# A change to a kernel

A Trainium2 kernel in raw Bass. Each change is traced through the code before it is run; then its result is given, and at the end why.

## The inputs

From the reference program:

~~~python
kernel_name = 'mk_decoder_preln_d1_seqx_r4_f2b62f'
~~~

The reference program's inputs, by name, type and shape:

~~~text
x: float32 [16, 128, 512]
ctx_2048: float32 [16, 128, 512]
mask_BxS2_ik0: int32 [16, 128]
L0_attn_time_maa_x: float32 [1, 1, 512]
L0_attn_time_maa_w: float32 [1, 1, 512]
L0_attn_time_maa_k: float32 [1, 1, 512]
L0_attn_time_maa_v: float32 [1, 1, 512]
L0_attn_time_maa_r: float32 [1, 1, 512]
L0_attn_time_maa_g: float32 [1, 1, 512]
L0_attn_time_maa_w1: float32 [512, 160]
L0_attn_time_maa_w2: float32 [5, 32, 512]
L0_attn_time_decay: float32 [1, 1, 512]
L0_attn_time_decay_w1: float32 [512, 64]
L0_attn_time_decay_w2: float32 [64, 512]
L0_attn_time_faaaa: float32 [8, 64]
L0_attn_W_r: float32 [512, 512]
L0_attn_W_k: float32 [512, 512]
L0_attn_W_v: float32 [512, 512]
L0_attn_W_g: float32 [512, 512]
L0_attn_W_o: float32 [512, 512]
L0_attn_ln_gamma: float32 [512]
L0_attn_ln_beta: float32 [512]
L0_xattn_Wq: float32 [512, 512]
L0_xattn_bq: float32 [512]
L0_xattn_Wk: float32 [512, 512]
L0_xattn_bk: float32 [512]
L0_xattn_Wv: float32 [512, 512]
L0_xattn_bv: float32 [512]
L0_xattn_Wo: float32 [512, 512]
L0_xattn_bo: float32 [512]
L0_xattn_ln_gamma: float32 [512]
L0_xattn_ln_beta: float32 [512]
L0_xattn_residual_scale: float32 []
L0_ffn_w1: float32 [2048, 512]
L0_ffn_b1: float32 [2048]
L0_ffn_w2: float32 [512, 2048]
L0_ffn_b2: float32 [512]
~~~

## The kernel

This version passes the check below. Parts that the changes do not touch are left out, as marked.

~~~python
from contextlib import ExitStack
import numpy as np
import concourse.bass as bass
from concourse import mybir
F32 = mybir.dt.float32
F32R = mybir.dt.float32r
BF16 = mybir.dt.bfloat16
I32 = mybir.dt.int32
I16 = mybir.dt.int16
ALU = mybir.AluOpType
ACT = mybir.ActivationFunctionType
AX_X = mybir.AxisListType.X
B, T, C = 16, 128, 512
P = 128
NC = C // P
PAIRS = B // 2
H, N = 8, 64
D_MIX, D_DECAY = 32, 64
MIX_ROWS = 3 * D_MIX + 2
LEVELS = [1, 2, 4, 8, 16, 32, 64]
XH, XD = 16, 32
FF = 2048
NF = FF // P
HALF = T // 2
EPS_LN = 1e-5
EPS_WKV = 1e-5 * 8.0 ** 2
LIMIT = 50.0 * float(np.sqrt(XD))
MAGIC = 1.5 * 2.0 ** 23
OFFSET = 16384.0
BYTES = {F32: 4, F32R: 4, I32: 4, BF16: 2}
def reached(item, first):
    return not isinstance(item, int) or item >= first
def wide(ap, shape):
    return ap.to_broadcast(shape)
def product(pe, out, w, x, first, last):
    (wh, wl), (xh, xl) = w, x
    pe.matmul(out, wh, xl, start=first, stop=False)
    pe.matmul(out, wl, xh, start=False, stop=False)
    return pe.matmul(out, wh, xh, start=False, stop=last)
class Space:
    def __init__(self, nc, at):
        self.nc, self.at, self.spots = nc, at, {}
    def put(self, name, shape, dt=F32):
        self.spots[name] = self.at
        t = self.nc.alloc_sbuf_tensor_at(name, shape, dt, offset=self.at)
        self.at += -(-int(np.prod(shape[1:])) * BYTES[dt] // 32) * 32
        return t
    def over(self, name, shape, dt, spot, skip=0):
        return self.nc.alloc_sbuf_tensor_at(name, shape, dt, offset=self.spots[spot] + skip)
def rwkv_parts(nc, a, x_out, persist, space, psum, ctx, late, semaphores):
    sb = space.put
    def sem(name):
        semaphores.append(ctx.enter_context(nc.semaphore("r_" + name)))
        return semaphores[-1]
    def kept(name):
# ... lines 56 to 62 stand in the diff
    PY = sb("PY", [P, NC, 2 * T])
    S = sb("S", [P, NC, 2 * T])
# ... lines 65 to 71 stand in the diff
    beta = sb("beta", [P, NC])
    spare = sb("spare", [P, 9])
    dg = sb("dg", [P, 2 * H])
    sm = sb("sm", [P, 3, 2 * H])
    maa = sb("maa", [P, NC])
    tdec = sb("tdec", [P, NC])
    stf = sb("stf", [P, 2, 6])
    mvf = sb("mvf", [P, 2, 2])
    vef = sb("vef", [P, 2])
    rsf = sb("rsf", [P, 2])
    shf = sb("shift_r", [P, 2])
    w2s = sb("w2s", [MIX_ROWS, 5, C], F32R)
    stack = sb("stack", [MIX_ROWS, 5, 2 * T], F32R)
    a4 = sb("a4", [P, 2 * T])
    sb("free", [P, 4 * T])
    xx = sb("xx", [P, NC, 2 * T])
    xnT = sb("xnT", [P, NC, 2, T + 1])
    xt = sb("xt", [P, 2, C])
    w1 = sb("w1", [P, NC, 5 * D_MIX])
    wd1 = sb("wd1", [P, NC, D_DECAY])
    wch = sb("wch", [P, FF // 4])
    xf = [sb(f"xf{s}", [P, NC, 2 * T]) for s in range(2)]
    for n in "kvg":
# ... lines 95 to 97 left out
    vmean = aw[1][:, 0:NC * H]
# ... lines 99 to 101 left out
    X2, L = (psum["S"][:, n:n + 2, :].rearrange("p j c -> p (j c)") for n in (0, 2))
# ... lines 103 to 123 left out
    A_wide = sem("A_wide")
# ... lines 125 to 128 left out
    g_stacked = sem("g_stacked")
    w2_in = sem("w2_in")
    w2_hi, w2_lo = sem("w2_hi"), sem("w2_lo")
    w2_stacked = kept("w2_stacked")
    ones_ready = sem("ones_ready")
    m_done = sem("m_done")
    mix_ready = sem("mix_ready")
    xf_ready = sem("xf_ready")
    hi_ready = sem("hi_ready")
    lo_ready = sem("lo_ready")
    wd1_done = sem("wd1_done")
    aw_ready = sem("aw_ready")
    wd2_done = sem("wd2_done")
    ew_ready = sem("ew_ready")
    decay_ready = sem("decay_ready")
    g_done, k_done, v_done, r_done = (sem(f"{n}_done") for n in "gkvr")
    g_tanh = sem("g_tanh")
    g_ready, k_ready, v_ready, r_ready = (sem(f"{n}_ready") for n in "gkvr")
    rk_ready = sem("rk_ready")
    bonus_done = sem("bonus_done")
    bonus_ready = sem("bonus_ready")
    level_half = sem("level_half")
    R_up = sem("R_up")
    K_up = sem("K_up")
    D_up = sem("D_up")
    A_part = sem("A_part")
    y_done = sem("y_done")
    bonus_v = sem("bonus_v")
    y_ready = sem("y_ready")
    v_sums = sem("v_sums")
    v_means = sem("v_means")
    v_centered = sem("v_centered")
    y_squared = sem("y_squared")
    y_sums = sem("y_sums")
    y_var = sem("y_var")
    y_rstd = sem("y_rstd")
    y_scaled = sem("y_scaled")
    z_affine = sem("z_affine")
    z_gated = sem("z_gated")
    y_turned = sem("y_turned")
    zh_ready = sem("zh_ready")
    zl_ready = sem("zl_ready")
    o_done = sem("o_done")
    xr_in = sem("xr_in")
    x1_ready = sem("x1_ready")
    x1_out = sem("x1_out")
    wch_in = sem("wch_in")
    wch_used = sem("wch_used")
# ... lines 177 to 183 stand in the diff
    w2_pieces = ((PY[:, :, :].rearrange("p k t -> p (k t)"), half["v"][0], half["r"][0], 0, 2),
                 (y[:, :, :].rearrange("p b c -> p (b c)"), half["v"][1], half["r"][1], 2, 4),
                 (S[:, :, :].rearrange("p k t -> p (k t)"), half["g"][0], half["g"][1], 4, 5))
    stage = {"k": A_flat, "r": K_flat, "v": A_flat, "g": raw_g[:, :, :].rearrange("p k c -> p (k c)"), "o": A_flat}
    split_order = "krvgo"
    STEPS = len(LEVELS)
    def chunks(t):
        return t.rearrange("p (k c) -> p k c", k=NC)
    def D_all(i):
        at = 2 * NC * T * (i % 2)
        return D[:, at:at + (2 * NC * T >> i)]
    def level_D(i, side):
        return D_all(i).rearrange("p (n two) -> p n two", two=2)[:, :, side]
    def tokens(t, i, side):
# ... lines 198 to 207 stand in the diff
        return t[:, :, :].rearrange("p k (b t) -> p (k b) t", b=2)
    def last_projections(p, q):
        return p is None and q == PAIRS - 1
    def last_levels(q, r):
        return q is None and r == PAIRS - 1
    def run(step):
        for s in range(PAIRS + 3):
            step(*(s - d if 0 <= s - d < PAIRS else None for d in range(4)))
    def sync(sp, x, ffn, done):
        sp.dma_start(xt[:, :, :], x_v[0]).then_inc(x_in, 16)
        sp.dma_start(mhalf[:, :], a["mhalf"]).then_inc(mhalf_in, 16)
        sp.dma_start(ident[:, :], a["ident"]).then_inc(ident_in, 16)
        for raw, _, _, j0, j1 in w2_pieces:
            piece = raw[0:D_MIX, 0:C * (j1 - j0)].rearrange("d (j c) -> d j c", c=C)
            sp.dma_start(piece, a["w2"].rearrange("(j d) c -> d j c", d=D_MIX)[:, j0:j1, :]).then_inc(w2_in, 16)
            sp.dma_start(raw[D_MIX:D_MIX + 1, 0:C * (j1 - j0)].rearrange("d (j c) -> d j c", c=C),
                         a["maar"].rearrange("(d j) c -> d j c", d=1)[:, j0:j1, :]).then_inc(w2_in, 16)
        sp.dma_start(maa[:, :], a["maa"]).then_inc(cload, 16)
        sp.dma_start(w1[:, :, :], a["w1"].rearrange("(k p) f -> p k f", p=P)).then_inc(cload, 16)
        sp.dma_start(wd1[:, :, :], a["wd1"].rearrange("(k p) f -> p k f", p=P)).then_inc(cload_late, 16)
        sp.dma_start(wd2[0:D_DECAY, :], a["wd2"]).then_inc(cload_late, 16)
        sp.dma_start(wd2[D_DECAY:2 * D_DECAY, :], a["wd2"]).then_inc(cload_late, 16)
        sp.dma_start(tdec[:, :], a["tdec"]).then_inc(cload_late, 16)
        sp.dma_start(masks[:, :, :], a["masks"]).then_inc(cload_late, 16)
# ... lines 232 to 234 left out
        def load_part(p, part):
            if p > 0 or part > 0:
                sp.wait_ge(wch_used, 4 * p + part)
            sp.dma_start(wch[:, :], a["wff"][p, :, FF // 4 * part:FF // 4 * (part + 1)]).then_inc(wch_in, 16)
        def step(n, p, q, r):
# ... lines 240 to 242 left out
            if last_projections(p, q):
# ... lines 244 to 248 left out
                x["first"]()
# ... lines 250 to 287 left out
        x["run"](ffn, done)
    def gpsimd(pool, x, ffn):
        for n in "kr":
            pool.dma_start(chunks(stage[n]), weights_v[n]).then_inc(wload[n], 16)
        def step(n, p, q, r):
            if r is not None:
                pool.wait_ge(bonus_ready, r + 1)
                pool.wait_ge(v_ready, r + 1)
                pool.tensor_tensor(PY[:, :, :].rearrange("p k t -> p (k t)").rearrange("p (g n) -> p g n", n=N),
                                   V[:, :, :].rearrange("p b (h n) -> p (b h) n", n=N),
                                   wide(dg[:, :].unsqueeze(2), [P, 2 * H, N]), ALU.mult).then_inc(bonus_v, 1)
                pool.wait_ge(y_var, r + 1)
                pool.tensor_tensor(sm[:, 2, :], sm[:, 1, :], mhalf[:, 0:2 * H], ALU.pow).then_inc(y_rstd, 1)
            if p == 0:
                for i, (_, high, _, j0, j1) in enumerate(w2_pieces):
                    pool.wait_ge(w2_hi, i + 1)
                    rows = high[0:D_MIX, :, :].rearrange("d k t -> d (k t)")[:, 0:C * (j1 - j0)]
                    for at in (0, D_MIX):
                        pool.dma_start(w2s[at:at + D_MIX, j0:j1, :].rearrange("d j c -> d (j c)"), rows).then_inc(w2_stacked, 16)
                    pool.dma_start(w2s[3 * D_MIX + 1:MIX_ROWS, j0:j1, :].rearrange("d j c -> d (j c)"),
                                   high[D_MIX:D_MIX + 1, :, :].rearrange("d k t -> d (k t)")[:, 0:C * (j1 - j0)]).then_inc(w2_stacked, 16)
                for i, (_, _, low, j0, j1) in enumerate(w2_pieces):
# ... lines 310 to 322 left out
    def scalar(act, x, ffn):
        def split_weight(n):
# ... lines 325 to 327 left out
            act.activation(W[n][0][:, :, :], chunks(stage[n]), ACT.Copy).then_inc(wsplit_hi, 1)
        def abs_sum(p, part):
            act.wait_ge(wch_in, 64 * p + 16 * (part + 1))
            at = 4 * p + part
            act.activation(wch[:, :], wch[:, :], ACT.Abs, accum_out=persist["abs_sum"][:, at:at + 1]).then_inc(wch_used, 1)
        def stack_rows(j, at):
            act.activation(stack[at:at + D_MIX, j, :], a4[D_MIX * j:D_MIX * j + D_MIX, :], ACT.Copy).then_inc(stacked, 1)
# ... lines 335 to 341 left out
            for j in range(4):
                stack_rows(j, 0)
        def stack_second(p):
            for j in range(4):
                stack_rows(j, 2 * D_MIX)
        def stack_last(p):
            act.wait_ge(a1_done, p + 1)
            act.wait_ge(stacked, 8 * (p + 1))
            act.wait_ge(a_lo, 4 * p + 1)
            for quarter in range(4):
                act.activation(a4[0:D_MIX, HALF * quarter:HALF * quarter + HALF],
                               X1[D_MIX * quarter:D_MIX * quarter + D_MIX, 2 * T:2 * T + HALF], ACT.Tanh).then_inc(a_tanh, 1)
            act.wait_ge(a_tanh, 5 * (p + 1))
            for at in (0, 2 * D_MIX):
                act.activation(stack[at:at + D_MIX, 4, :], a4[0:D_MIX, :], ACT.Copy).then_inc(g_stacked, 1)
        def hi(p, j):
            n = "wkvgr"[j]
            act.wait_ge(xf_ready, 5 * p + j + 1)
            if p > 0:
                act.wait_ge({"k": k_done, "v": v_done, "g": g_done, "r": r_done}[n], p)
            if n == "r":
                if p > 1:
                    act.wait_ge(o_done, p - 1)
# ... lines 365 to 377 stand in the diff
            f, s_, t_ = p is not None, q is not None, r is not None
            if s_:
                hi(q, 4)
            if t_:
                act.wait_ge(bonus_done, r + 1)
                if r > 0:
                    act.wait_ge(bonus_v, r)
                act.activation(dg[:, :], L[:, 0:2 * H], ACT.Copy).then_inc(bonus_ready, 1)
            if last_levels(q, r):
                x["high_ctx"](0)
                x["high_x"](0)
                act.wait_ge(v_done, PAIRS)
                x["split_weight"]("v")
                act.wait_ge(g_done, PAIRS)
                x["split_weight"]("o")
            if f:
                act.wait_ge(xn_turned, p + 1)
                if p > 0:
                    act.wait_ge(xf_ready, 5 * p)
                else:
                    act.wait_ge(zeroed, 1)
                act.activation(xn_now(), X1[:, :].rearrange("p (g t) -> p g t", t=T), ACT.Copy).then_inc(xnT_ready, 1)
                if first:
                    for i, (raw, high, _, j0, j1) in enumerate(w2_pieces):
                        act.wait_ge(w2_in, 6 * 16)
                        act.activation(high[0:D_MIX + 1, :, :].rearrange("d k t -> d (k t)")[:, 0:C * (j1 - j0)],
                                       raw[0:D_MIX + 1, 0:C * (j1 - j0)], ACT.Copy).then_inc(w2_hi, 1)
# ... lines 405 to 407 left out
            if s_:
# ... lines 409 to 411 left out
                elif q > 1:
                    act.wait_ge(level_half, 2 * STEPS * (q - 1))
                    act.wait_ge(K_up, 12 * (q - 1))
                act.activation(K[:, q % 2, :], X0[:, :], ACT.Copy).then_inc(k_ready, 1)
# ... lines 416 to 419 left out
            if f:
                stack_second(p)
                stack_last(p)
                if first:
# ... lines 424 to 442 left out
            if s_:
                act.wait_ge(r_done, q + 1)
                if q > 0:
                    act.wait_ge(level_half, 2 * STEPS * q)
                act.activation(R[:, :, :].rearrange("p g t -> p (g t)"), X1[:, :], ACT.Copy).then_inc(r_ready, 1)
# ... lines 448 to 452 left out
            if f:
# ... lines 454 to 456 left out
                act.activation(aw[p % 2][:, :], L[:, 0:T], ACT.Tanh).then_inc(aw_ready, 1)
            if s_:
# ... lines 459 to 465 left out
                for k in range(NC):
                    act.activation(D[:, 2 * T * k:2 * T * (k + 1)].rearrange("p (b t) -> p b t", b=2),
                                   X2[:, :].rearrange("p (b k t) -> p k b t", b=2, k=NC)[:, k, :, :], ACT.Exp,
# ... lines 469 to 471 left out
            if s_:
# ... lines 473 to 476 left out
                act.activation(V[:, :, :].rearrange("p b c -> p (b c)"), X0[:, :], ACT.Copy).then_inc(v_ready, 1)
            if t_:
# ... lines 479 to 483 left out
                for k in range(NC):
                    act.activation(z[:, k, :], X2[:, 2 * T * k:2 * T * (k + 1)], ACT.Identity,
# ... lines 486 to 488 left out
            if t_:
# ... lines 490 to 493 left out
                act.activation(half["r"][0][:, :, :], z, ACT.Copy).then_inc(zh_ready, 1)
# ... lines 495 to 511 left out
            if first:
# ... lines 513 to 520 left out
    def tensor(pe, x, ffn):
        def turn(out, in_):
            return pe.transpose(out, in_, ident[:, :])
        def mix(p, j, ps):
            if j == 0:
                if p == 0:
                    pe.wait_ge(w2_stacked, 12 * 16)
                    pe.wait_ge(ones_ready, 1)
                pe.wait_ge(stacked, 8 * p + 5)
                pe.wait_ge(a_lo, 4 * p + 1)
            elif j == 1:
                pe.wait_ge(stacked, 8 * (p + 1))
                pe.wait_ge(a_lo, 4 * (p + 1))
            elif j == 3:
                pe.wait_ge(g_stacked, 3 * (p + 1))
            at = (0, 1, 2, 4, 3)[j]
            for k in range(NC):
                mm = pe.matmul(ps[:, 2 * T * k:2 * T * (k + 1)], w2s[:, at, P * k:P * k + P], stack[:, at, :], start=True, stop=True)
            mm.then_inc(m_done, 1)
        def channel_major(n, ps, m):
            xh, xl = half[n]
            for k in range(NC):
                mm = product(pe, ps[:, 2 * T * m:2 * T * (m + 1)],
                             (W[n][0][:, k, P * m:P * m + P], W[n][1][:, k, P * m:P * m + P]),
                             (xh[:, k, :], xl[:, k, :]), k == 0, k == NC - 1)
            return mm
        def token_major(n, xs, ps, b):
            xh, xl = xs
            for k in range(NC):
                mm = product(pe, ps[:, C * b:C * b + C],
# ... lines 551 to 562 stand in the diff
                pe.wait_ge(k_ready, r + 1)
                pe.wait_ge(r_ready, r + 1)
                pe.wait_ge(bonus_ready, r + 1)
            if i == 1:
                if r > 0:
                    pe.wait_ge(x1_ready, r)
# ... lines 569 to 575 stand in the diff
                    pe.wait_ge(K_up, 12 * r + 2 * i - 1 + part)
# ... lines 577 to 585 stand in the diff
            if t_:
                if r == 0:
                    pe.wait_ge(setup, 5)
                pe.wait_ge(rk_ready, r + 1)
# ... lines 590 to 596 stand in the diff
                                       start=True, stop=True)
                mm.then_inc(bonus_done, 1)
            if f:
                pe.wait_ge(xn_ready, 2 * (p + 1))
                if p > 0:
                    pe.wait_ge(mix_ready, 5 * p)
                for k in range(NC):
                    for b in range(2):
                        mm = turn(X1[:, (2 * k + b) * T:(2 * k + b + 1) * T], xt[:, b, P * k:P * k + P])
                mm.then_inc(xn_turned, 1)
            if s_:
                if q == 0:
                    pe.wait_ge(wsplit_lo, 1)
                else:
                    pe.wait_ge(g_ready, q)
                pe.wait_ge(lo_ready, 4 * q + 1)
                pe.wait_ge(mix_ready, 5 * q + 3)
                channel_major("k", X0, 0)
            last = last_levels(q, r)
            if t_:
                level(r, 0)
            if s_:
                channel_major("k", X0, 1)
# ... lines 620 to 662 left out
            if f:
                pe.wait_ge(a_tanh, 5 * p + 1)
                for k in range(NC):
                    for quarter in range(4):
                        mm = pe.matmul(X1[D_MIX * quarter:D_MIX * quarter + D_MIX, 2 * T:2 * T + HALF], w1[:, k, 4 * D_MIX:5 * D_MIX],
                                       xf[0][:, k, HALF * quarter:HALF * quarter + HALF], start=k == 0, stop=k == NC - 1)
                mm.then_inc(a1_done, 1)
            if t_:
                level(r, 6)
            if last:
                x["k_chunk"](0, 0)
            if f:
                if p == 0:
                    pe.wait_ge(cload_late, 8 * 16)
                if s_:
                    pe.wait_ge(k_ready, q + 1)
                mix(p, 0, X0)
            if s_:
                if f:
                    pe.wait_ge(a_tanh, 5 * (p + 1))
                channel_major("r", X1, 0)
            if f:
                pe.wait_ge(mix_ready, 5 * p + 1)
# ... lines 686 to 692 stand in the diff
                channel_major("r", X1, 1).then_inc(r_done, 1)
            if t_:
                values(1).then_inc(y_done, 1)
            if last:
                x["k_chunk"](0, 1)
                x["k_chunk"](0, 2)
                x["k_chunk"](0, 3)
                x["sum_weights"]()
                x["project_bv"]()
                x["v_rows"](0, 0)
            if f:
                pe.wait_ge(xf_ready, 5 * p + 1)
                for k in range(NC):
                    for b in range(2):
                        mm = pe.matmul(L[D_DECAY * b:D_DECAY * b + D_DECAY, 0:T], wd1[:, k, :],
                                       xf[1][:, k, T * b:T * b + T], start=k == 0, stop=k == NC - 1)
                mm.then_inc(wd1_done, 1)
                pe.wait_ge(mix_ready, 5 * p + 2)
                mix(p, 2, X0)
            if s_:
                pe.wait_ge(aw_ready, q + 1)
                if t_:
                    pe.wait_ge(y_ready, r + 1)
                for k in range(NC):
                    for b in range(2):
                        rows = slice(D_DECAY * b, D_DECAY * b + D_DECAY)
                        mm = pe.matmul(X2[:, C * b + T * k:C * b + T * k + T], wd2[rows, P * k:P * k + P], aw[q % 2][rows, :], start=True, stop=True)
                mm.then_inc(wd2_done, 1)
# ... lines 721 to 735 left out
            if t_:
# ... lines 737 to 739 left out
                for k in range(NC):
                    for b in range(2):
                        mm = turn(X2[:, (2 * k + b) * T:(2 * k + b + 1) * T], y[:, b, P * k:P * k + P])
# ... lines 743 to 757 left out
            if t_:
# ... lines 759 to 761 left out
                for b in range(2):
                    mm = token_major("o", half["r"], X2, b)
# ... lines 764 to 768 left out
    def vector(dve, x, ffn):
# ... lines 770 to 799 left out
                    maa[:, k:k + 1], xnT[:, k, :, 1:T + 1], ALU.mult, ALU.add).then_inc(xxx_ready, 1)
        def mix(p, j):
            dve.wait_ge(m_done, 5 * p + j + 1)
            if j == 0:
                if p > 0:
                    dve.wait_ge(hi_ready, 4 * p)
            elif j == 1:
                dve.wait_ge(a1_done, p + 1)
            elif j == 2:
                dve.wait_ge(wd1_done, p + 1)
            else:
                dve.wait_ge(hi_ready, 4 * p + j - 2)
                dve.wait_ge(lo_ready, 4 * p + j - 2)
            ps = (X0, X0, X0, X1, X1)[j]
            dve.tensor_tensor(xf[(j + 1) % 2][:, :, :].rearrange("p k t -> p (k t)"), ps[:, :],
                              xx[:, :, :].rearrange("p k t -> p (k t)"), ALU.mult).then_inc(mix_ready, 1)
        def xf_sum(p, j):
            dve.wait_ge(mix_ready, 5 * p + j + 1)
            out = xf[(j + 1) % 2]
            dve.tensor_tensor(eights(out), eights(out), xn_now(), ALU.add).then_inc(xf_ready, 1)
        def lo(p, j):
            dve.wait_ge(hi_ready, 4 * p + j)
            xh, xl = half["wkvgr"[j]]
# ... lines 823 to 837 stand in the diff
                dve.wait_ge(level_half, 2 * (STEPS * r + i) + part + 1)
                if i == 0:
                    dve.wait_ge(decay_ready, r + 1)
                    dve.wait_ge(rk_ready, r + 1)
                else:
                    dve.wait_ge(R_up, 12 * r + 2 * i)
                    dve.wait_ge(D_up, 5 * r + i)
                    dve.wait_ge(K_up, 12 * r + 2 * i)
                groups = slice(NC * part, NC * (part + 1))
                right = R[:, groups, :].rearrange("p g (n two m) -> p (g n) two m", two=2, m=m)[:, :, 1, :]
                count = NC * T // (2 * m)
                decay = level_D(i, 0)[:, count * part:count * (part + 1)]
                dve.tensor_tensor(right, right, wide(decay.unsqueeze(2), right.shape), ALU.mult).then_inc(R_up, 1)
                left = K[:, r % 2, NC * T * part:NC * T * (part + 1)].rearrange("p (n two m) -> p n two m", two=2, m=m)[:, :, 0, :]
                late = level_D(i, 1)[:, count * part:count * (part + 1)]
                dve.tensor_tensor(left, left, wide(late.unsqueeze(2), left.shape), ALU.mult).then_inc(K_up, 1)
            if i < 5:
                dve.tensor_tensor(D_all(i + 1), level_D(i, 0), level_D(i, 1), ALU.mult).then_inc(D_up, 1)
                if i > 0:
                    dve.wait_ge(A_part, 5 * r + i)
                elif r > 0:
                    dve.wait_ge(y_done, r)
                if i > 0:
                    absorb(i)
                accept(i)
        heads = [P, 2 * H, N]
        def by_head(t):
            return t[:, :, :].rearrange("p b (h n) -> p (b h) n", n=N)
        def y_front(r):
# ... lines 867 to 870 left out
            dve.tensor_tensor(y[:, :, :].rearrange("p b c -> p (b c)"), X2[:, :], PY[:, :, :].rearrange("p k t -> p (k t)"), ALU.add).then_inc(y_ready, 1)
        def rk(q):
            dve.wait_ge(r_ready, q + 1)
            dve.wait_ge(k_ready, q + 1)
            dve.tensor_tensor(PY[:, :, :].rearrange("p k t -> p (k t)"), X1[:, :], K[:, q % 2, :], ALU.mult).then_inc(rk_ready, 1)
# ... lines 876 to 884 left out
        def y_stats(r):
            dve.wait_ge(y_squared, r + 1)
            dve.tensor_reduce(sm[:, 0, :], ysq.rearrange("p b (h n) -> p (b h) n", n=N), AX_X, ALU.add).then_inc(y_sums, 1)
            dve.wait_ge(y_sums, r + 1)
            dve.tensor_scalar(sm[:, 1, :], sm[:, 0, :], 1.0 / N, EPS_WKV, ALU.mult, ALU.add).then_inc(y_var, 1)
        def y_scale(r):
            dve.wait_ge(y_rstd, r + 1)
            dve.tensor_tensor(by_head(y), by_head(y), wide(sm[:, 2, :].unsqueeze(2), heads), ALU.mult).then_inc(y_scaled, 1)
# ... lines 893 to 896 left out
        def center_v():
            per_head = stage["v"].rearrange("p (g n) -> p g n", n=N)
# ... lines 899 to 901 left out
            dve.tensor_scalar(vmean, vmean, 1.0 / N, None, ALU.mult).then_inc(v_means, 1)
            dve.wait_ge(v_means, 1)
            dve.tensor_tensor(per_head, per_head, wide(vmean.unsqueeze(2), [P, NC * H, N]), ALU.subtract).then_inc(v_centered, 1)
        def prepare():
            dve.wait_ge(cload_late, 8 * 16)
            dve.wait_ge(setup, 1)
            for par in range(2):
                dve.tensor_copy(usel[N * par:N * par + N, :, par], bonus[N * par:N * par + N, :]).then_inc(setup, 1)
            dve.tensor_scalar(gamma[:, :], gamma[:, :], 0.5, None, ALU.mult).then_inc(setup, 1)
            dve.tensor_scalar(beta[:, :], beta[:, :], 0.5, None, ALU.mult).then_inc(setup, 1)
        def step(n, p, q, r):
            first = p == 0
# ... lines 914 to 934 left out
            if f:
                maa_x(p)
                if first:
                    for i, (raw, high, low, j0, j1) in enumerate(w2_pieces):
                        dve.wait_ge(w2_hi, i + 1)
                        cut = slice(0, C * (j1 - j0))
# ... lines 941 to 943 left out
                    dve.tensor_scalar(stack[3 * D_MIX:MIX_ROWS, :, :].rearrange("d j t -> d (j t)"),
                                      wide(ident[3 * D_MIX:MIX_ROWS, 0:1], [2, 5 * 2 * T]), 0.0, 1.0, ALU.mult, ALU.add).then_inc(ones_ready, 1)
# ... lines 946 to 950 left out
            if first:
                split_weight("k")
            if first:
# ... lines 954 to 1012 left out
            if q == 0:
                split_weight("o")
                dve.wait_ge(wsplit_lo, 5)
                dve.memset(A_flat, 0.0).then_inc(zeroed, 1)
# ... lines 1017 to 1028 left out
            if first:
                split_weight("r")
            if t_:
# ... lines 1032 to 1034 left out
                dve.tensor_tensor(flat, flat, X2[:, :], ALU.add).then_inc(x1_ready, 1)
# ... lines 1036 to 1042 left out
def cross_parts(nc, a, x_out, persist, space, psum, ctx, semaphores):
    over = space.over
    small = Space(nc, space.spots["w1"] + 4 * NC * 2 * T)
    sb = small.put
    def sem(name):
        semaphores.append(ctx.enter_context(nc.semaphore("c_" + name)))
        return semaphores[-1]
# ... lines 1050 to 1066 left out
    K = over("Kx", [P, NC, 2 * T], F32, "xgh")
    V = over("Vx", [P, 2, C], F32, "xgl")
    wq = over("wq", [P, PAIRS, FF], BF16, "R")
    o = over("o", [P, NC, 2, T], F32, "R", 8 * FF * 2)
    rec = over("rec", [P, 2, C], F32, "R", 9 * FF * 2)
# ... lines 1072 to 1080 left out
    keep = sb("keep", [P, B], I32)
# ... lines 1082 to 1144 left out
    def sync(sp):
# ... lines 1146 to 1149 left out
        def first():
# ... lines 1151 to 1189 left out
        def finish(f, done):
            for n in range(2, 4):
                step(*(n - s if n >= s else None for s in range(4)))
            for semaphore in done:
# ... lines 1194 to 1203 left out
            f["rows"]()
# ... lines 1205 to 1218 left out
        return {"first": first, "load_weight": load_weight, "constants": constants, "bias_rows": bias_rows, "early": early, "run": finish}
# ... lines 1220 to 1243 left out
    def scalar(act):
        def split_weight(n):
            act.wait_ge(wload[n], 16)
            act.activation(W[n][0][:, :, :], chunks(stage[n]), ACT.Copy).then_inc(wsplit_hi, 1)
        def attend(q, b):
            act.wait_ge(clipped, 2 * q + b + 1)
            e = E[b][:, :, :, :].rearrange("p j k t -> p (j k t)")
            act.activation(e, e, ACT.Exp, scale=float(1.0 / np.sqrt(XD))).then_inc(exps, 1)
        def add_bias(p, ps, bias, out, done, ready):
            act.wait_ge(done, p + 1)
            if reached(p, 1):
                act.wait_ge(scores_done, 2 * p)
            for k in range(NC):
                act.activation(out[:, k, :], ps[:, 2 * T * k:2 * T * (k + 1)], ACT.Identity, bias=bias[:, k:k + 1]).then_inc(ready, 1)
        def high_ctx(p):
# ... lines 1259 to 1261 left out
            act.activation(flat(cs[0]), flat(ct), ACT.Copy).then_inc(ch_ready, 1)
        def high_x(p):
            act.wait_ge(x_turned, p + 1)
            act.activation(flat(xs[0]), PFb[:, :], ACT.Copy).then_inc(xh_ready, 1)
# ... lines 1266 to 1269 left out
        def bias_k(p):
            add_bias(p, PFb, bk, K, k_done, k_ready)
# ... lines 1272 to 1275 left out
        def bias_high():
            act.wait_ge(bias_sum, 1)
            act.activation(bias2[:, :], brow[:, :], ACT.Copy).then_inc(bias_hi, 1)
        def copy_v(p):
# ... lines 1280 to 1282 left out
            act.activation(flat(V), PFa[:, :], ACT.Copy).then_inc(v_ready, 1)
        def copy_delta(r):
# ... lines 1285 to 1287 left out
            act.activation(d[:, :, :], S[:, 0:2, :], ACT.Copy).then_inc(delta, 1)
        def high_out(q):
# ... lines 1290 to 1292 left out
            act.activation(flat(os_[0]), o[:, :, :, :].rearrange("p k b t -> p (k b t)"), ACT.Copy).then_inc(oh_ready, 1)
# ... lines 1294 to 1343 left out
    def tensor(pe):
        def turn(ps, src, signal):
            for k in range(NC):
                for b in range(2):
                    mm = pe.transpose(ps[:, (2 * k + b) * T:(2 * k + b + 1) * T], src[:, b, P * k:P * k + P], ident[:, :])
            mm.then_inc(signal, 1)
        def channel_major(n, x, ps, m, k):
            xh, xl = x
            return product(pe, ps[:, 2 * T * m:2 * T * (m + 1)],
                           (W[n][0][:, k, P * m:P * m + P], W[n][1][:, k, P * m:P * m + P]),
                           (xh[:, k, :], xl[:, k, :]), k == 0, k == NC - 1)
        def add_row(ps):
            pe.matmul(ps, ones2[:, :], bias2[:, :], start=True, stop=False)
# ... lines 1357 to 1362 left out
        def token_major(n, x, ps, b, k, first):
            xh, xl = x
            return product(pe, ps, (xh[:, k, T * b:T * b + T], xl[:, k, T * b:T * b + T]),
                           (W[n][0][:, k, :], W[n][1][:, k, :]), first, k == NC - 1)
        def out_high(ps, b):
            for k in range(NC):
                high = os_[0][:, k, T * b:T * b + T]
                pe.matmul(ps, high, W["o"][1][:, k, :], start=False, stop=False)
                pe.matmul(ps, high, W["o"][0][:, k, :], start=False, stop=False)
        def out_low(ps, b):
            for k in range(NC):
                mm = pe.matmul(ps, os_[1][:, k, T * b:T * b + T], W["o"][0][:, k, :], start=False, stop=k == NC - 1)
# ... lines 1375 to 1387 left out
        def scores(q, b):
# ... lines 1389 to 1395 left out
            for k in range(NC):
                for j in range(4):
                    rows = slice(XD * j, XD * j + XD)
                    mm = pe.matmul(S[:, j, T * k:T * k + T], K[rows, k, T * b:T * b + T], Q[rows, k, T * b:T * b + T],
                                   start=True, stop=True)
            mm.then_inc(scores_done, 1)
        def weigh(q, b):
# ... lines 1403 to 1406 left out
            for k in range(NC):
                for j in range(4):
                    channels = slice(P * k + XD * j, P * k + XD * j + XD)
                    pe.matmul(S[XD * j:XD * j + XD, 2 * b, T * k:T * k + T], V[:, b, channels], E[b][:, j, k, :], start=True, stop=True)
# ... lines 1411 to 1505 left out
    def vector(dve):
# ... lines 1507 to 1524 left out
        def low(p, halves, ps, hi, ready):
            dve.wait_ge(hi, p + 1)
            dve.tensor_tensor(flat(halves[1]), ps, flat(halves[0]).bitcast(F32), ALU.subtract).then_inc(ready, 1)
# ... lines 1528 to 1558 left out
        def last_gain(r):
            dve.wait_ge(d_norm, 2 * (r + 1))
            dve.tensor_tensor(d[:, :, :], d[:, :, :], wide(lng[:, :].unsqueeze(1), [P, 2, C]), ALU.mult).then_inc(d_affine, 1)
        def last_shift(r):
            dve.wait_ge(d_affine, 2 * r + 1)
            dve.tensor_tensor(d[:, :, :], d[:, :, :], wide(lnb[:, :].unsqueeze(1), [P, 2, C]), ALU.add).then_inc(d_affine, 1)
# ... lines 1565 to 1575 left out
        def prepare():
# ... lines 1577 to 1584 left out
            for at in (0, XD):
                dve.tensor_copy(bvw[:, :, at:at + 1], bvc[:, :].unsqueeze(2)).then_inc(bv_wide, 1)
            dve.tensor_scalar(ones2[:, :], wide(mhalf[:, 0:1], [P, T]), -2.0, None, ALU.mult).then_inc(bias_lo, 1)
# ... lines 1588 to 1623 left out
        def lower_bias():
            dve.wait_ge(bias_hi, 1)
            rows = slice(XD, XD + 1)
            dve.tensor_tensor(bias2[rows, :], brow[rows, :], bias2[rows, :].bitcast(F32), ALU.subtract).then_inc(bias_lo, 1)
        def bounds():
# ... lines 1629 to 1632 left out
            for w in range(2):
                for side in range(2):
                    at = PAIRS * side + 4 * w
                    dve.tensor_scalar(persist["bounds"][:, at:at + 4], wide(ws[:, w:w + 1], [P, 4]), 0.5 - side, None, ALU.mult).then_inc(setup, 1)
# ... lines 1637 to 1668 left out
def ffn_parts(nc, a, x_out, persist, space, psum, ctx):
    def sem(name):
        return ctx.enter_context(nc.semaphore("f_" + name))
    sb = Space(nc, space.spots["Wkh"]).put
# ... lines 1673 to 1681 left out
    sb = Space(nc, space.spots["xkh"]).put
# ... lines 1683 to 1685 left out
    sb = Space(nc, space.spots["xnT"]).put
# ... lines 1687 to 1701 left out
    S = psum["S"]
# ... lines 1703 to 1723 left out
    def low_half(t, at, n):
        return t[:, at:at + n].bitcast(BF16).rearrange("p (c two) -> p c two", two=2)[:, :, 0]
# ... lines 1726 to 1729 left out
    def sync(sp):
# ... lines 1731 to 1735 left out
        def rows():
# ... lines 1737 to 1757 left out
        return {"open": open_early, "rows": rows, "step": lambda n: step(*turns(n)), "rest": rest}
    def gpsimd(pool):
        def front(f):
# ... lines 1761 to 1770 left out
            for i in range(3):
# ... lines 1772 to 1775 left out
                pool.tensor_copy(pc[:, 3 * i:3 * i + 3], wide(pr[:, i:i + 1], [P, 3])).then_inc(s_piece, 1)
# ... lines 1777 to 1811 left out
    def scalar(act):
# ... lines 1813 to 1816 left out
        def copy_x(t):
            act.wait_ge(s_x_turned, t + 1)
            act.wait_ge(s_p_turned, t + 1)
            act.activation(xqT[t % 2][:, 0:NC, :], turned(t)[:, 0:NC, :].bitcast(I16), ACT.Copy, bias=-OFFSET).then_inc(s_xT_ready, 1)
            act.activation(xqT[t % 2][:, NC, :], turned(t)[:, NC, :], ACT.Copy).then_inc(s_pT_ready, 1)
        def center(m):
            act.wait_ge(s_gelu, m + 1)
            act.activation(s2[m % 2][:, 1:2], s2[m % 2][:, 0:1], ACT.Copy, scale=-1.0 / FF).then_inc(s_mean, 1)
# ... lines 1825 to 1828 left out
        def copy_h(b):
# ... lines 1830 to 1832 left out
            act.activation(hqT[b % 2][:, :, :], TH[:, :, :].bitcast(I16), ACT.Copy, bias=-OFFSET).then_inc(s_hT_ready, 1)
# ... lines 1834 to 1851 left out
    def tensor(pe):
# ... lines 1853 to 1872 left out
        def product(t):
# ... lines 1874 to 1879 left out
            for n in range(FF // C):
                cols = slice(C * n, C * n + C)
# ... lines 1882 to 1885 left out
        def out(b, part):
            if part == 0:
# ... lines 1888 to 1890 left out
            for k in range(NF // 2 * part, NF // 2 * (part + 1)):
                mm = pe.matmul(O[:, :], hqT[b % 2][:, k, :], w2q[:, k, :], start=k == 0, stop=k == NF - 1)
            if part == 1:
# ... lines 1894 to 1999 left out
def decoder_layer(nc, a, out):
# ... lines 2001 to 2003 left out
    with ExitStack() as ctx:
        projections = ctx.enter_context(nc.psum_tensor("P4", [P, 4, C], F32))
        psum = {"F": projections, "S": ctx.enter_context(nc.psum_tensor("S4", [P, 4, C], F32))}
        for n, at in (("X0", 0), ("X1", 2)):
            psum[n] = projections[:, at:at + 2, :].rearrange("p j c -> p (j c)")
        with ExitStack() as early:
            early_semaphores = []
            first = rwkv_parts(nc, a, out, persist, space, psum, early, ctx, early_semaphores)
            second, persist["wq"] = cross_parts(nc, a, out, persist, space, psum, ctx, [])
        third = ffn_parts(nc, a, out, persist, space, psum, ctx)
        with nc.Block() as block:
            @block.sync
            def _(sp):
                first["sync"](sp, second["sync"](sp), third["sync"](sp), early_semaphores)
            @block.gpsimd
            def _(pool):
                first["gpsimd"](pool, second["gpsimd"](pool), third["gpsimd"](pool))
            @block.scalar
            def _(act):
                first["scalar"](act, second["scalar"](act), third["scalar"](act))
            @block.tensor
            def _(pe):
                first["tensor"](pe, second["tensor"](pe), third["tensor"](pe))
            @block.vector
            def _(dve):
                first["vector"](dve, second["vector"](dve), third["vector"](dve))
def kernel(**inputs):
    import concourse.bacc as bacc
    from concourse.bass_utils import run_bass_kernel_spmd
    def attn(name):
        return np.asarray(inputs["L0_attn_" + name])
# ... lines 2035 to 2045 stand in the diff
        "x": np.asarray(inputs["x"]),
        "ident": np.eye(P, dtype=np.float32),
        "masks": masks,
        "mhalf": np.full((P, 16), -0.5, np.float32),
        "w1": attn("time_maa_w1"),
        "w2": attn("time_maa_w2").reshape(5 * D_MIX, C),
        "wd1": attn("time_decay_w1"),
        "wd2": attn("time_decay_w2"),
        "maa": chunked(attn("time_maa_x"))[:, 0],
        "maar": np.concatenate([attn("time_maa_" + n).reshape(1, C) for n in "wkvrg"]),
        "tdec": chunked(attn("time_decay"))[:, 0],
        "u": attn("time_faaaa").reshape(NC, 2, N).transpose(1, 2, 0).reshape(P, NC),
        "gamma": chunked(attn("ln_gamma"))[:, 0], "beta": chunked(attn("ln_beta"))[:, 0],
        "wff": np.concatenate([w1.T.reshape(NC, P, FF),
                               w2.T.reshape(4, NF // 4, P, C).transpose(0, 2, 1, 3).reshape(4, P, FF)]),
    }
    for n in "rkvgo":
        arrays["W" + n] = attn("W_" + n).T
    def cross(name):
        return np.asarray(inputs["L0_xattn_" + name])
    for n in "qkvo":
        arrays["X" + n] = cross("W" + n).T
    arrays.update({
        "ctx": np.asarray(inputs["ctx_2048"]).reshape(PAIRS, 2, T, NC, P).transpose(0, 4, 3, 1, 2),
        "keep": np.asarray(inputs["mask_BxS2_ik0"]).T,
# ... lines 2071 to 2073 left out
        "b1": np.asarray(inputs["L0_ffn_b1"]), "b2": np.asarray(inputs["L0_ffn_b2"]),
    })
    nc = bacc.Bacc("TRN2", target_bir_lowering=False, num_devices=1)
    arrays = {n: np.ascontiguousarray(v) for n, v in arrays.items()}
# ... lines 2078 to 2082 left out
~~~

## The check

Each version is built for the chip and then run in the instruction-level simulator with its race detector on. The run must end, and the outputs must be finite and agree with the reference within bounds. A version can fail by a data race, a semaphore race, a deadlock, NaN or inf, wrong values, a read of memory that it has not written, or a refusal by the build. The simulator fills memory that was never written with NaN and refuses most reads of bytes that still belong to an earlier tile.

## Change 1, to the kernel above

~~~diff
--- before.py
+++ after.py
@@ -56,7 +56,7 @@
         return late.enter_context(nc.semaphore("r_" + name))
     R = sb("R", [P, 2 * NC, T])
     sb("unused", [P, 2 * NC, T])
-    A = sb("A", [P, 2, 2, NC, T])
+    A = sb("A", [P, 2, 2, 2, NC, HALF])
     K = sb("K", [P, 2, NC * 2 * T])
     D = sb("D", [P, 3 * NC * T])
     V = sb("V", [P, 2, C])
@@ -65,7 +65,7 @@
     y = sb("y", [P, 2, C])
     half = {"r": (sb("xrh", [P, NC, 2 * T], F32R), sb("xrl", [P, NC, 2 * T], F32R))}
     W = {n: (sb(f"W{n}h", [P, NC, C], F32R), sb(f"W{n}l", [P, NC, C], F32R)) for n in "okrvg"}
-    masks = sb("masks", [P, len(LEVELS), HALF], I32)
+    masks = sb("masks", [P, len(LEVELS) - 1, HALF // 2], I32)
     usel = sb("usel", [P, NC, 2])
     bonus = sb("bonus", [P, NC])
     gamma = sb("gamma", [P, NC])
@@ -177,7 +177,8 @@
     x_v = a["x"].rearrange("(n b) t c -> n t b c", b=2)
     o_v = x_out.rearrange("(n b) t c -> n t b c", b=2)
     weights_v = {n: a["W" + n].rearrange("(k p) c -> p k c", p=P) for n in "kgvro"}
-    A_flat = A[:, :, :, :, :].rearrange("p a b k t -> p (a b k t)")
+    A_flat = A[:, :, :, :, :, :].rearrange("p w a b k t -> p (w a b k t)")
+    within, across = A[:, 0, :, :, :, :], A[0:HALF, 1, :, :, :, :]
     K_flat = K[:, :, :].rearrange("p s n -> p (s n)")
     ysq = PY[:, :, :].rearrange("p k t -> p (k t)").rearrange("p (b c) -> p b c", b=2)
     z = y[:, :, :].rearrange("p b c -> p (b c)").rearrange("p (k t) -> p k t", k=NC)
@@ -198,10 +199,16 @@
         return t.rearrange("p (n two m) -> p n two m", two=2, m=LEVELS[i])[:, :, side, :]
     def head_rows(par):
         return slice(N * par, N * par + N)
-    def right_tokens(par, g, i):
-        return R[head_rows(par), g, :].rearrange("p (n two m) -> p n two m", two=2, m=LEVELS[i])[:, :, 1, :]
+    def half_rows(side):
+        return slice(HALF * side, HALF * side + HALF)
+    def right_tokens(par, g, side, i):
+        return R[head_rows(par), g, half_rows(side)].rearrange("p (n two m) -> p n two m", two=2, m=LEVELS[i])[:, :, 1, :]
+    def level_banks(i):
+        return (L, X2)[i % 2][:, :].rearrange("p (a c) -> p a c", a=2)[:, :, 0:C // 2]
     def level_ps(i):
-        return (L, X2)[i % 2][:, :].rearrange("p (a b k t) -> p a b k t", a=2, b=2, k=NC)
+        return level_banks(i).rearrange("p a (b k t) -> p a b k t", b=2, k=NC)
+    def last_level_ps():
+        return level_banks(STEPS - 1).rearrange("p a (k t) -> p a k t", k=NC)
     def xn_now():
         return xnT[:, :, :, 1:T + 1].rearrange("p k b t -> p (k b) t")
     def eights(t):
@@ -365,13 +372,16 @@
             act.activation(half[n][0][:, :, :], xf[(j + 1) % 2][:, :, :], ACT.Copy).then_inc(hi_ready, 1)
         def accept_wide(r, i):
             act.wait_ge(level_half, 2 * (STEPS * r + i + 1))
-            if i == 5:
-                act.wait_ge(A_part, 5 * (r + 1))
+            if i == STEPS - 1:
+                for b in range(2):
+                    act.activation(across[:, :, b, :, :], last_level_ps()[half_rows(b), :, :, :], ACT.Copy).then_inc(A_wide, 1)
+                return
+            act.wait_ge(A_part, 5 * (r + 1))
             m = LEVELS[i]
-            for left in range(0, T, 2 * m):
-                rows = slice(left, left + m)
-                out = A[rows, :, :, :, left + m:left + 2 * m].rearrange("p a b k m -> p (a b k) m")
-                got = level_ps(i)[rows, :, :, :, left // 2:left // 2 + m].rearrange("p a b k m -> p (a b k) m")
+            for side in range(2):
+                rows = slice(HALF * side, HALF * side + m)
+                out = within[rows, :, :, :, m:HALF].rearrange("p a b k m -> p a (b k) m")
+                got = level_ps(i)[rows, :, :, :, :].rearrange("p a b k m -> p a (b k) m")
                 act.activation(out, got, ACT.Copy).then_inc(A_wide, 1)
         def step(n, p, q, r):
             first = p == 0
@@ -551,12 +561,24 @@
                              (xh[:, k, T * b:T * b + T], xl[:, k, T * b:T * b + T]),
                              (W[n][0][:, k, :], W[n][1][:, k, :]), k == 0, k == NC - 1)
             return mm
-        def values(b):
+        def within_rows(b, side, h, first, last):
+            rows = half_rows(side)
+            return pe.matmul(X2[rows, C * b + N * h:C * b + N * h + N], within[rows, h % 2, b, h // 2, :],
+                             V[rows, b, N * h:N * h + N], start=first, stop=last, skip_group_check=True)
+        def across_rows(b, h, first, last):
+            return pe.matmul(X2[half_rows(1), C * b + N * h:C * b + N * h + N], across[:, h % 2, b, h // 2, :],
+                             V[half_rows(0), b, N * h:N * h + N], start=first, stop=last, skip_group_check=True)
+        def values(part):
             for h in range(H):
-                for late in range(2):
-                    rows = slice(HALF * late, HALF * late + HALF)
-                    mm = pe.matmul(X2[rows, C * b + N * h:C * b + N * h + N], A[:, h % 2, b, h // 2, rows],
-                                   V[:, b, N * h:N * h + N], start=True, stop=True)
+                if part == 0:
+                    across_rows(0, h, h == 0, False)
+                    within_rows(1, 1, h, h == 0, False)
+                else:
+                    within_rows(0, 1, h, False, h == H - 1)
+                mm = within_rows(part, 0, h, h == 0, h == H - 1)
+            if part == 1:
+                for h in range(H):
+                    mm = across_rows(1, h, False, h == H - 1)
             return mm
         def level(r, i):
             if i == 0:
@@ -569,7 +591,6 @@
             elif i > 1:
                 pe.wait_ge(A_part, 5 * r + i - 1)
             ps = level_ps(i)
-            left = T - LEVELS[i] if LEVELS[i] >= N // 2 else T
             for part in range(2):
                 if i > 0:
                     pe.wait_ge(R_up, 12 * r + 2 * i - 1 + part)
@@ -577,9 +598,16 @@
                 for k in range(NC // 2 * part, NC // 2 * (part + 1)):
                     for b in range(2):
                         g = 2 * k + b
-                        for par in range(2):
-                            mm = pe.matmul(ps[0:left, par, b, k, :], K[head_rows(par), r % 2, T * g:T * g + left],
-                                           right_tokens(par, g, i), start=True, stop=True)
+                        if i == STEPS - 1:
+                            for par in range(2):
+                                mm = pe.matmul(last_level_ps()[half_rows(b), par, k, :], K[head_rows(par), r % 2, T * g:T * g + HALF],
+                                               R[head_rows(par), g, half_rows(1)], start=True, stop=True)
+                            continue
+                        for side in range(2):
+                            for par in range(2):
+                                at = T * g + HALF * side
+                                mm = pe.matmul(ps[half_rows(side), par, b, k, :], K[head_rows(par), r % 2, at:at + HALF],
+                                               right_tokens(par, g, side, i), start=True, stop=True)
                 mm.then_inc(level_half, 1)
         def step(n, p, q, r):
             f, s_, t_ = p is not None, q is not None, r is not None
@@ -590,7 +618,7 @@
                 if r + 1 < PAIRS:
                     pe.wait_ge(aw_ready, r + 2)
                 if r > 0:
-                    pe.wait_ge(A_wide, 3 * r)
+                    pe.wait_ge(A_wide, 4 * r)
                 for b in range(2):
                     for k in range(NC):
                         mm = pe.matmul(L[:, H * b + 2 * k:H * b + 2 * k + 2], PY[:, k, T * b:T * b + T], usel[:, k, :],
@@ -686,7 +714,7 @@
                 mix(p, 1, X0)
             if t_:
                 pe.wait_ge(A_part, 5 * (r + 1))
-                pe.wait_ge(A_wide, 3 * (r + 1))
+                pe.wait_ge(A_wide, 4 * (r + 1))
                 pe.wait_ge(v_ready, r + 1)
                 values(0)
             if s_:
@@ -823,15 +851,15 @@
             dve.tensor_tensor(xl[:, :, :], xf[(j + 1) % 2][:, :, :], xh[:, :, :].bitcast(F32), ALU.subtract).then_inc(lo_ready, 1)
         def accept(i):
             m = LEVELS[i]
-            if i == 0:
-                out = A[:, :, :, :, :].rearrange("p a b k (n two) -> p (a b k) n two", two=2)[:, :, :, 1]
-                got = level_ps(i).rearrange("p a b k n -> p (a b k) n")
-                dve.tensor_tensor(out, got, wide(masks[:, 0, :].bitcast(F32).unsqueeze(1), [P, 4 * NC, HALF]), ALU.mult).then_inc(A_part, 1)
-                return
-            out = A[:, :, :, :, :].rearrange("p a b k (n two m) -> p (a b k) n two m", two=2, m=m)[:, :, :, 1, :]
-            got = level_ps(i).rearrange("p a b k (n m) -> p (a b k) n m", m=m)
-            mask = wide(masks[:, i, :].rearrange("p (n m) -> p n m", m=m).unsqueeze(1), [P, 4 * NC, HALF // m, m])
-            dve.copy_predicated(out, mask, got).then_inc(A_part, 1)
+            for par in range(2):
+                out = within[:, par, :, :, :].rearrange("p b k (n two m) -> p (b k) n two m", two=2, m=m)[:, :, :, 1, :]
+                got = level_ps(i)[:, par, :, :, :].rearrange("p b k (n m) -> p (b k) n m", m=m)
+                mask = wide(masks[:, i, :].rearrange("p (n m) -> p n m", m=m).unsqueeze(1), [P, 2 * NC, HALF // 2 // m, m])
+                if i == 0:
+                    done = dve.tensor_tensor(out, got, mask.bitcast(F32), ALU.mult)
+                else:
+                    done = dve.copy_predicated(out, mask, got)
+            done.then_inc(A_part, 1)
         def level(r, i):
             m = LEVELS[i]
             for part in range(2):
@@ -2035,11 +2063,11 @@
     def chunked(v):
         v = np.asarray(v).reshape(-1, NC, P)
         return np.ascontiguousarray(v.transpose(2, 0, 1))
-    masks = np.zeros((P, len(LEVELS), HALF), np.int32)
-    for i, m in enumerate(LEVELS):
-        for j in range(HALF):
-            start = j // m * 2 * m
-            masks[start:start + m, i, j] = 1
+    masks = np.zeros((P, len(LEVELS) - 1, HALF // 2), np.int32)
+    for i, m in enumerate(LEVELS[:-1]):
+        for j in range(HALF // 2):
+            for start in (j // m * 2 * m, HALF + j // m * 2 * m):
+                masks[start:start + m, i, j] = 1
     masks[:, 0] = masks[:, 0].astype(np.float32).view(np.int32)
     w1, w2 = np.asarray(inputs["L0_ffn_w1"]), np.asarray(inputs["L0_ffn_w2"])
     arrays = {
~~~

### Trace

1. The diff, hunk by hunk.
- `A` becomes [P,2,2,2,NC,HALF]: 2048 fp32 per partition, as before. `masks` shrinks to [P,6,32].
- New views: `within` (w=0, 128 partitions) and `across` (w=1, partitions 0:64).
- New `half_rows`. `right_tokens` takes a side. `level_ps` uses columns 0:256 of each of two banks. New `last_level_ps`.
- `accept_wide`: two copies for level 5, two for level 6, each incrementing `A_wide`.
- `values(part)`: accumulation groups in `X2` with `skip_group_check=True`.
- PE `level`: `left` removed; 64-partition matmuls per side, with a separate form for level 6.
- `A_wide` waits go from 3 to 4 per pair.
- DVE `accept`: two instructions, one `A_part` increment.
- Host masks are rebuilt.

2. Shapes. `X2` is banks 0-1 of `S4` and `L` is banks 2-3. `level_banks(i)` is [P,2,256], with a=par selecting the bank. For `level_ps`, 256=(2,4,t) gives t=32. `right_tokens` takes 64 tokens, split (n,2,m), and keeps 32; the output `ps[half_rows(side), par, b, k, :]` is [64,32], which matches. For `last_level_ps`, t=64; the output is [64,64] against moving `R[..., half_rows(1)]` of 64 columns. Level 6 uses `L`, columns 0:256 of banks 2 and 3.

3. Row tiles in `level`. par=0 reads partitions 0:64 and writes the first bank; par=1 reads 64:128 and writes the second. Different row tiles therefore never share a bank. Sides differ only in output partitions, that is, column tiles. Each matmul has `start=True, stop=True`, so cleared bits do no harm.

4. Masks. Partition p=64·side+s holds key token s of that half; column j=(n,jj) is query token 2mn+m+jj. The valid keys are 2mn..2mn+m-1, which is `start = j // m * 2 * m`, and the same range plus 64 for side 1. For m=1, j=31: rows 62 and 126. For m=16, j=31: rows 32:48 and 96:112. The mask view is [P,8,32//m,m], three free dims, the same shape as `out` and `got`. For i=0 the mask is bitcast to F32 and row 0 holds float bits. The multiply reads all 128 partitions of columns 0:256, all written in step 2, so no NaN enters.

5. Does the mask for level 0 leave the rest of `within` defined? `dve.memset(A_flat, 0.0)` at q==0 covers all 2048 elements. Level 0 rewrites odd columns for every pair, zeroing off-mask entries; later levels then fill their blocks. Column 0 and the other even, unmasked entries stay zero from the memset. `absorb(i)` and the call sites of `accept_wide` are left out.

6. `accept_wide`. Level 5 (m=32): rows 0:32 and 64:96, columns 32:64 of `within`, from 32 PSUM columns; shapes are [32,2,8,32] on both sides. `(b k)` merges, since b steps 256 and k steps 64 in `A`, and 128 and 32 in PSUM. The wait `A_part >= 5*(r+1)` orders these copies after level 4. Level 6: `across[:, :, b]` is [64,2,4,64]. For b=1 the input starts at partition 64 and the output at 0; the start partitions are quadrant-aligned, and `stack_last` shows ScalarE copies with shifted partitions. All of `across` is rewritten each pair. Both copies follow `level_half >= 14(r+1)`.

7. `A_wide` count. The old code gave 2 (left=0,64) plus 1, that is 3; the new gives 2+2=4. For r=0 `values` waits for 4, for r=7 for 32. The bonus write into `L` waits for 4r. Both constants match.

8. Can the single `A_part` increment fire before the par=0 instruction ends? The Trainium skill, "PSUM — Partial Sum Buffer", gives the VectorE queue as strict FIFO, with engine-attached increments firing on completion. The second instruction streams through the same in-order datapath and reads nothing the first wrote. `dve.wait_ge(A_part, 5 * r + i)` still counts 5 per pair, so the write-after-write chain between levels holds. The overwrite of `across` by pair r+1 follows `y_done` of r through the PE: level 6 of r+1 is issued after `values(1)` of r, and matmuls complete in order before `level_half` rises.

9. Banks in `values(0)`. The Trainium skill, "PSUM — Partial Sum Buffer", warns that different row tiles must not write one bank at once, and that the collision measured is per bank × quadrant. Per h the order is:
- `across_rows(0)`: row tile 0, bank 0, partitions 64:128.
- `within_rows(1,1)`: row tile 64, bank 1, partitions 64:128.
- `within_rows(0,0)`: row tile 0, bank 0, partitions 0:64.
Bank 0 sees only row tile 0 and bank 1 only row tile 64.

10. Banks in `values(1)`. `within_rows(0,1)` is row tile 64 into bank 0, and `within_rows(1,0)` is row tile 0 into bank 1. The trailing `across_rows(1)` loop is row tile 0 into bank 1, the same tile as its neighbours. Across the two parts, bank 0 partitions 64:128 passes from row tile 0 to row tile 64, and bank 1 partitions 64:128 from row tile 64 to row tile 0. Is anything between them? `channel_major("r", X1, 1)` stands directly before `values(1)`: 12 full-array matmuls with K=128, into another tensor. That call sits under `if s_`, as `r_done` shows. With p=s-1, q=s-2... correcting: `step(n, p, q, r)` has n=s, p=s-1, q=s-2, r=s-3, so for r=7, q is None and the call is skipped. Then `values(0)` runs straight into `values(1)`. The tail is across(0,h=7) [tile 0, bank 0, 64:128], within(1,1,7), within(0,0,7) [tile 0, bank 0, 0:64], followed by within(0,1,h=0) [tile 64, bank 0, 64:128].

11. Does that boundary collide? The direct predecessor writes bank 0 in quadrants 0-1 and the new matmul writes quadrants 2-3, so no bank × quadrant is shared. The last writer of quadrants 2-3 from tile 0 is across(0,7), three instructions back; within(0,0,7) uses the same array rows after it, and within(1,1,7) uses tile 64's rows, which the new weights load must replace. The columns also differ, 448:512 against 0:64. No semaphore separates them, and the Trainium skill does not say how far tiled matmuls overlap past a conflicting row group. The last lines of the old 686-692 block are printed and add no wait there. This stays a possible conflict on the last pair only.

12. Written-bits. Bank 0, quadrants 2-3: across(0,0) starts and clears; h=1..7 overwrite on clear bits and set them. `within_rows(0,0,0)` clears quadrants 0-1 only. In part 1, `within_rows(0,1,h,False)` accumulates on set bits. Bank 1, quadrants 2-3: within(1,1,0) starts; `within_rows(1,0,0,True)` clears quadrants 0-1 only; across(1,h) accumulates. The intervening `channel_major` writes `X1`. Late tokens get within plus across, early tokens within only, as the old full-K product gave.

13. Weighing. Shapes, masks, counts and written-bits close. No fault is certain on every schedule. The riskiest access is `within_rows(0, 1, h, False, h == H - 1)` at r=7, entering bank 0 from row tile 64; its neighbour `within_rows(part, 0, ...)` writes other quadrants, which closes the direct collision. A bank-level conflict report there is the main risk, with a builder refusal second. The forecast is a pass.

Verdict before the run: it passes the check (chance of passing: 66 in 100).

### Result

The version failed with a data race.

~~~text
PsumBankConflict: PSUM bank conflict (core 0): PE WRITE(S4) and the earlier PE WRITE(S4) both use PSUM bank 4, partitions 64-95, and nothing orders them: the earlier instruction is PE instruction #646 and engine PE is only synchronized with PE instructions through #608. PSUM collision: two Tensor Engine matmuls from different row tiles (stationary operands at SBUF partitions 0 and 64, tiling mode 64x64) write the same PSUM bank quadrant (partitions 64-127 and 64-127) without ordering. The PE array runs different row tiles of one tiling mode concurrently; on trn2 this is NRT error 1004 (PSUM_COLLISION) at 4 or more fp32 columns per matmul and silently wrong sums at 1-2 columns.
Prior Instruction I-3102 :  PE Matmult out=[dt.float32@S4_set+131520:[[2048, 64], [1, 64]]] in=[dt.float32@V_59_set+448:[[1024, 64], [1, 64]], dt.float32@A_56_set+1728:[[2048, 64], [1, 64]]] start_tensor_calc=False stop_tensor_calc=False tile_size=(64, 64) tile_position=(0, 64) 
Current Instruction I-3117 :  PE Matmult out=[dt.float32@S4_set+131072:[[2048, 64], [1, 64]]] in=[dt.float32@V_59_set+65536:[[1024, 64], [1, 64]], dt.float32@A_56_set+131072:[[2048, 64], [1, 64]]] start_tensor_calc=False stop_tensor_calc=False tile_size=(64, 64) tile_position=(64, 64) 
~~~

## Trying a fix

Offset 131520 of the earlier write I-3102 is partition 64, column 448: `across_rows(0, 7, ...)`, row tile 0. I-3117, at 131072, is `within_rows(0, 1, 0, ...)` of `values(1)`, row tile 64. Both write bank 4, partitions 64-127. The earlier write is PE #646; synchronization reaches only #608. The numbers leave 14 instructions between, which fits two closing `within_rows` and the 12 matmuls of `channel_major("r", X1, 1)`. So step 11's boundary is unordered even with that call present, not on the last pair only. The new split of the product over two row tiles set it off. Bank 5 has the mirror case: `within_rows(1, 1, ...)`, then `across_rows(1, ...)`. Both sums need both tiles, so reordering within the two parts cannot help; one completion wait between the parts orders both.

~~~diff
--- before.py
+++ after.py
@@ -153,4 +153,5 @@
     D_up = sem("D_up")
     A_part = sem("A_part")
+    y_half = sem("y_half")
     y_done = sem("y_done")
     bonus_v = sem("bonus_v")
@@ -717,8 +718,9 @@
                 pe.wait_ge(A_wide, 4 * (r + 1))
                 pe.wait_ge(v_ready, r + 1)
-                values(0)
+                values(0).then_inc(y_half, 1)
             if s_:
                 channel_major("r", X1, 1).then_inc(r_done, 1)
             if t_:
+                pe.wait_ge(y_half, r + 1)
                 values(1).then_inc(y_done, 1)
             if last:
~~~

`values(0)` returns its last matmul, and matmuls complete in issue order, so `y_half` at r + 1 covers every write of the first part before a row tile changes bank. The increment precedes its wait on the same engine, so no deadlock follows, and it counts once per pair. Risks are one more semaphore in the total and in the list cleared at the end, and a later fault in the unseen rest that this stop hid. A pass is likely. Chance of passing: 85 in 100.

The patched version passed the check.

The run passed, so the conflict is gone and no second fault shows in the check; the patched version was not run on a chip. This cures the fault and keeps the row-tile split. It gives up any overlap of `values(1)` with unfinished `values(0)` matmuls, on pairs whose tiles might not have met too. That the semaphores are "cleared at the end" guesses at the left-out body of `for semaphore in done:`.

## Why change 1 failed

The rule is in the message: writes from different row tiles of one tiling mode into one bank × quadrant need an ordering, and for the checker neither queue order nor intervening matmuls count. The old `values` contracted over all 128 rows, so it had one row tile. The Trainium skill, "TensorE: Matmul & The Clock Gate", says that matmuls finish in program order, so a wait on the last matmul of `values(0)` covers them all.

The message gives error 1004 on trn2 for such writes at 4 or more columns; these have 64. At r=7 `channel_major("r", X1, 1)` is skipped, so the two writes stand closest there; no run on a chip is shown.

The trace in hindsight. Steps 10 and 11 found both instructions and then excused them. Step 10 answered "Is anything between them?" with `channel_major("r", X1, 1)` and let its 12 matmuls stand for an ordering. Step 11 concluded "a possible conflict on the last pair only", although it had itself noted "No semaphore separates them". The printed code of the failing version has no `pe.wait_ge` between `values(0)` and `values(1)` for any r, so the crossing is unordered on every pair.

Step 11's supports fail too. within(0,0,7) writes partitions 0:64, another column tile, and gives only queue order. within(1,1,7) shares its row tile with the new matmul, but that too is only queue order. "The columns also differ" does not help, because collisions go by bank × quadrant, not by address.

Step 13 closed the risk on the neighbour's quadrants instead of on the last writer of the same quadrants. The second-bank crossing named in step 10 was never tested in the trace; the wait in the patched version covers it.

To carry over. When a change splits matmuls into row tiles, list for each PSUM bank × quadrant the successive writers and their row tiles. At each change of row tile within one tiling mode, require that PE has first waited, directly or through a chain of waits over other engines, for the completion of the earlier write or of a later matmul, or that an explicit drain on PE stands between the two writes. Do not count intervening matmuls or disjoint columns as ordering.
